# A change to a kernel

A Trainium2 kernel in raw Bass. Each change is traced through the code before it is run; then its result is given, and at the end why.

## The inputs

From the reference program:

~~~python
kernel_name = 'mk_seq_preln_d1_jaxref_r8_2e1bd5'
_drawn_inputs = setup_inputs
def setup_inputs(seed: int=0):
    np.random.seed(seed)
    _w = jnp.asarray
    def _L0_attn_setup():
        import math
        import jax, jax.numpy as jnp
        import numpy as np
        H = 16
        EPS = 1e-06
        def _rmsnorm(x, w):
            xf = x.astype(jnp.float32)
            y = xf * jax.lax.rsqrt(jnp.mean(xf * xf, axis=-1, keepdims=True) + EPS)
            return (y * w).astype(x.dtype)
        key = jax.random.key(seed)
        ks = jax.random.split(key, 4)
        B, S, D = (4, 192, 256)
        return {'x': jax.random.normal(ks[0], (B, S, D), jnp.float32), 'w_qkv': jax.random.normal(ks[1], (D, 3 * D), jnp.float32) * (1.0 / math.sqrt(D)), 'b_qkv': jnp.zeros((3 * D,), jnp.float32), 'q_ln_w': jnp.ones((D,), jnp.float32), 'k_ln_w': jnp.ones((D,), jnp.float32), 'w_out': jax.random.normal(ks[2], (D, D), jnp.float32) * (1.0 / math.sqrt(D)), 'b_out': jnp.zeros((D,), jnp.float32)}
    _L0_attn_in = _L0_attn_setup()
    def _L0_ffn_setup():
        import jax, jax.numpy as jnp
        import numpy as np
        HIDDEN = 256
        INTER = 688
        LUT_SIZE = 16
        def _ghost_linear(x, idx, lut):
            w = lut[idx]
            return jnp.einsum('bsh,oh->bso', x, w)
        key = jax.random.key(seed)
        k_x, k_lut, k_g, k_u, k_d = jax.random.split(key, 5)
        x = jax.random.normal(k_x, (2, 512, HIDDEN), dtype=jnp.float32)
        lut = jax.random.normal(k_lut, (LUT_SIZE,), dtype=jnp.float32) * 0.02
        gate_idx = jax.random.randint(k_g, (INTER, HIDDEN), 0, LUT_SIZE, dtype=jnp.int32)
        up_idx = jax.random.randint(k_u, (INTER, HIDDEN), 0, LUT_SIZE, dtype=jnp.int32)
        down_idx = jax.random.randint(k_d, (HIDDEN, INTER), 0, LUT_SIZE, dtype=jnp.int32)
        return {'x': x, 'lut': lut, 'gate_idx': gate_idx, 'up_idx': up_idx, 'down_idx': down_idx}
    _L0_ffn_in = _L0_ffn_setup()
    _d = {'L0_attn_x': _L0_attn_in['x'], 'L0_attn_w_qkv': _L0_attn_in['w_qkv'], 'L0_attn_b_qkv': _L0_attn_in['b_qkv'], 'L0_attn_q_ln_w': _L0_attn_in['q_ln_w'], 'L0_attn_k_ln_w': _L0_attn_in['k_ln_w'], 'L0_attn_w_out': _L0_attn_in['w_out'], 'L0_attn_b_out': _L0_attn_in['b_out'], 'L0_ffn_lut': _L0_ffn_in['lut'], 'L0_ffn_gate_idx': _L0_ffn_in['gate_idx'], 'L0_ffn_up_idx': _L0_ffn_in['up_idx'], 'L0_ffn_down_idx': _L0_ffn_in['down_idx']}
    _x0 = _d['L0_attn_x']
    _d['L0_attn_x'] = jax.random.normal(jax.random.fold_in(jax.random.key(seed), 1), (4, 1024, 256), dtype=_x0.dtype)
    del _x0
    return _d
def setup_inputs(seed=0):
    import zlib
    import numpy as np
    out = dict(_drawn_inputs(seed))
    spreads = {'L0_attn_b_qkv': (0.0, 0.1),
     'L0_attn_q_ln_w': (1.0, 0.6),
     'L0_attn_k_ln_w': (1.0, 0.587),
     'L0_attn_b_out': (0.0, 0.1)}
    factors = {}
    for name, (base, spread) in spreads.items():
        noise = np.random.default_rng([zlib.crc32(name.encode()), seed]).standard_normal(out[name].shape)
        drawn = base * np.exp(spread * noise) if base else spread * noise
        out[name] = jnp.asarray(drawn.astype(out[name].dtype))
    for name, factor in factors.items():
        out[name] = (out[name] * factor).astype(out[name].dtype)
    return out
~~~

## The kernel

This version passes the check below. Parts that the changes do not touch are left out, as marked.

~~~python
import struct
from contextlib import ExitStack
import concourse.bass as bass
from concourse import mybir
F32 = mybir.dt.float32
F32R = mybir.dt.float32r
BF16 = mybir.dt.bfloat16
I32 = mybir.dt.int32
ALU = mybir.AluOpType
ACT = mybir.ActivationFunctionType
AX_X = mybir.AxisListType.X
P = 128
BANK = 512
MASKED = -1.0e30
LEAST = -3.0e38
TWO_ONES = struct.unpack("<f", struct.pack("<I", 0x3F803F80))[0]
class Tally:
    def __init__(self, eng):
        self.eng, self.seen = eng, {}
    def __call__(self, sem, by=1):
        name = sem.name
        self.seen[name] = (sem, self.seen.get(name, (sem, 0))[1] + by)
        return self.seen[name][1]
    def count(self, sem):
        return self.seen.get(sem.name, (sem, 0))[1]
    def settle(self):
        self.eng.drain()
        for sem, n in self.seen.values():
            self.eng.sem_inc(sem, -n)
        self.seen = {}
def layer_kernel(nc, x, w_qkv, b_qkv, q_ln_w, k_ln_w, w_out, b_out, lut, gate_idx, up_idx, down_idx, out):
    B, S, D = x.shape
    H = 16
    HD = D // H
    INTER = gate_idx.shape[0]
    NLUT = lut.shape[0]
    KD = D // P
    RT = S // P
    GH = 4
    NG = H // GH
    QC = 256
    NQC = S // QC
    NTERM = 6
    Q_PART = [0, 0, 0, 1, 1, 2]
    K_PART = [0, 1, 2, 0, 1, 0]
    KROWS = NTERM * HD
    SROWS = KROWS + 3
    OC = (INTER + P - 1) // P
    OCP = OC * P
    LAST = INTER - (OC - 1) * P
    WCOLS = 2 * KD * OCP + OC * D
    UP0, DOWN0 = KD * OCP, 2 * KD * OCP
    NCH = WCOLS // BANK
    LUTB = NCH // (B - 1)
    assert NCH % (B - 1) == 0 and RT == 8 and KD == 2 and D == 256
    CH = 512
    NCHUNK = B * S // CH
    TC = CH // P
    UNITS = [(qc, kt) for qc in range(NQC) for kt in range(2 * qc + 2)]
    NU = len(UNITS)
    CHUNK_END = {UNITS.index((qc, 2 * qc + 1)): qc for qc in range(NQC)}
    def is_diag(l):
        qc, kt = UNITS[l]
        return kt >= 2 * qc
    def width(l):
        qc, kt = UNITS[l]
        return P if kt == 2 * qc + 1 else QC
    FILLS = [
        [(0, 0, 128, 0, True), (2, 0, 384, 128, True)],
# ... lines 70 to 73 left out
        [(7, 0, 512, 0, False)],
        [(4, 512, 128, 0, True), (6, 512, 384, 128, True)],
        [(7, 512, 512, 0, True)],
        [(1, 0, 256, 0, True), (5, 512, 256, 256, True)],
    ]
    NF = len(FILLS) * GH
    FILL_UNITS = 12
    PER = NF // FILL_UNITS
    ORDER = []
    for t in range(RT + 1):
        if t < RT:
            ORDER += [("X", t), ("QK", t)]
        if t:
            ORDER.append(("T", t - 1))
    STATS_UNIT = FILL_UNITS
    def place_jobs(nxt):
        jobs = {u: [] for u in range(NG * NU)}
        for t, u in enumerate([0, 0, 1, 2, 3, 5, 6, 7]):
            jobs[u].append(("V", t))
        taken = set()
        for g in range(NG):
            for l, qc in CHUNK_END.items():
                u = NU * g + l + 3
                if u < NG * NU:
                    jobs[u].append(("C", g, qc))
                    taken.add(u)
            if g < NG - 1 or nxt:
                jobs[NU * g + FILL_UNITS + 1].append(("N", (g + 1) % NG))
                taken.add(NU * g + FILL_UNITS + 1)
        if nxt:
            free = [u for u in range(STATS_UNIT + 3, 3 * NU - 6) if u not in taken]
            for u, job in zip(free, ORDER, strict=False):
                jobs[u].append(job)
            assert len(free) >= len(ORDER)
        g0 = (NG - 1) * NU
        for u, job in [(5, ("OT", 0)), (6, ("OP", 0)), (7, ("OP", 1)), (9, ("OT", 1)), (10, ("OP", 2)),
                       (11, ("OP", 3)), (15, ("OT", 2)), (16, ("OP", 4)), (17, ("OP", 5))]:
            jobs[g0 + u].append(job)
        return jobs
    TAIL = [("C", NG - 1, NQC - 1), ("OT", 3), ("OP", 6), ("OP", 7)]
    with ExitStack() as ctx:
        def sb(name, shape, dt=F32):
            return ctx.enter_context(nc.sbuf_tensor(name, shape, dt))
        def sem(name):
            return ctx.enter_context(nc.semaphore(name))
# ... lines 119 to 125 left out
        ones3 = sb("ones3", [3, P], BF16)
        lut_sb = sb("lut_sb", [P, NLUT])
        xin = sb("xin", [P, RT, D])
        xn = sb("xn", [P, 2, D])
# ... lines 130 to 140 left out
        mdiag = sb("mdiag", [P, GH * RT])
        mfull = sb("mfull", [P, GH * RT])
        mrow = sb("mrow", [P, GH * RT])
        mrest = sb("mrest", [P, 2, GH * RT])
        mcut = sb("mcut", [P, 3, GH * RT], BF16)
        mcutT = sb("mcutT", [P, P], BF16)
        oT = sb("oT", [P, 2, QC])
        rden = sb("rden", [P, 2, GH])
        attn = sb("attn", [P, RT, D])
        attnT = sb("attnT", [P, 2, KD, P])
        xres = sb("xres", [P, 2, D])
        x2t = sb("x2t", [P, 2, D])
        idxT = sb("idxT", [P, WCOLS], BF16)
        wlook = sb("wlook", [P, WCOLS])
        picked = sb("picked", [P, 3, BANK])
        tick = sb("tick", [P, 8])
        with ExitStack() as attention:
            def sba(name, shape, dt=F32):
                return attention.enter_context(nc.sbuf_tensor(name, shape, dt))
            sqj = sba("sqj", [P, 2, D], BF16)
            qkraw = sba("qkraw", [P, 2, 2 * D])
            qkn = sba("qkn", [P, 2 * D])
            parts = sba("parts", [P, 3, 4, S], BF16)
            rest = sba("rest", [P, 2, BANK])
            qs = [sba(f"qs{g}", [P, GH, S], BF16) for g in range(NG)]
            ks = [sba(f"ks{g}", [P, GH, S], BF16) for g in range(NG)]
            vaug = sba("vaug", [P, RT, H, 32])
        whi = sb("whi", [P, WCOLS], F32R)
        wlo = sb("wlo", [P, WCOLS], F32R)
        xTh = sb("xTh", [P, 2, KD, CH], F32R)
        xTl = sb("xTl", [P, 2, KD, CH], F32R)
        hhi = sb("hhi", [P, OC, CH], F32R)
        hlo = sb("hlo", [P, OC, CH], F32R)
        parts_dram = nc.dram_tensor("parts_scratch", (3, 4, P, S), BF16, kind="Internal").ap()
        x2_dram = nc.dram_tensor("x2_scratch", (B * S, D), F32, kind="Internal").ap()
        sc = ctx.enter_context(nc.psum_tensor("sc", [P, 2, GH, QC], F32))
        mx = ctx.enter_context(nc.psum_tensor("mx", [P, 2, BANK], F32))
        ov = ctx.enter_context(nc.psum_tensor("ov", [P, BANK], F32))
        ms = ctx.enter_context(nc.psum_tensor("ms", [P, BANK], F32))
        scf = sc[:].rearrange("p a h q -> p (a h q)")
        MISC = [ms[:, :]] + [scf[:, BANK * i:BANK * (i + 1)] for i in range(3)]
# ... lines 182 to 185 left out
        idx_cast, idx_bank, idx_bank_free = sem("idx_cast"), sem("idx_bank"), sem("idx_bank_free")
        xin_used = sem("xin_used")
        xn_ready, xn_free = sem("xn_ready"), sem("xn_free")
        misc_free = [sem(f"misc_free{i}") for i in range(4)]
        misc_act, misc_dve = sem("misc_act"), sem("misc_dve")
        var_ready, rstd_ready = sem("var_ready"), sem("rstd_ready")
        ss_ready, rs_ready, qkn_ready = sem("ss_ready"), sem("rs_ready"), sem("qkn_ready")
        p1_ready, r1_ready, p2_ready, rest_free = sem("p1_ready"), sem("r1_ready"), sem("p2_ready"), sem("rest_free")
        parts_ready, parts_stored = sem("parts_ready"), sem("parts_stored")
        stack_ready = [sem(f"stack_ready{g}") for g in range(NG)]
        stack_free = sem("stack_free")
        fill_ready, fill_free = sem("fill_ready"), sem("fill_free")
        mcut_ready, mcutT_ready = sem("mcut_ready"), sem("mcutT_ready")
        shift_ready = sem("shift_ready")
        sc_ready = sem("sc_ready")
        exp_full, exp_diag, masked = sem("exp_full"), sem("exp_diag"), sem("masked")
        av_done, oT_ready = sem("av_done"), sem("oT_ready")
        xres_in = [sem("xres_in0"), sem("xres_in1")]
        x2_ready = sem("x2_ready")
        x2_stored = [sem("x2_stored0"), sem("x2_stored1")]
        picked_ready, picked_free, lut_done = sem("picked_ready"), sem("picked_free"), sem("lut_done")
        dve_self, pool_self = sem("dve_self"), sem("pool_self")
        f_x2_in = [sem("f_x2_in0"), sem("f_x2_in1")]
        f_x2_used = sem("f_x2_used")
        f_w_ready, f_w_hi = sem("f_w_ready"), sem("f_w_hi")
        stacks_read = sem("stacks_read")
        f_xn_ready = sem("f_xn_ready")
        f_tr_ready, f_xhi_ready, f_xT_ready = sem("f_tr_ready"), sem("f_xhi_ready"), sem("f_xT_ready")
        f_gu_ready, f_silu_ready, f_gu_free, f_h_ready = sem("f_gu_ready"), sem("f_silu_ready"), sem("f_gu_free"), sem("f_h_ready")
        f_y_ready, f_y_free, f_out_ready = sem("f_y_ready"), sem("f_y_free"), sem("f_out_ready")
        f_stored = [sem("f_stored0"), sem("f_stored1")]
# ... lines 217 to 229 left out
        GB = [scf[:, 0:BANK], scf[:, BANK:2 * BANK]]
        UB = [scf[:, 2 * BANK:3 * BANK], scf[:, 3 * BANK:4 * BANK]]
        YB = [mx[:, 0, :], mx[:, 1, :]]
        TB = [ov[:, :], ms[:, :]]
        block = ctx.enter_context(nc.Block())
        @block.sync
        def _(sp):
# ... lines 237 to 248 left out
            def parts_out():
                for half in range(2):
                    sp.wait_ge(parts_ready, n(parts_ready))
                    cols = slice(half * S // 2, (half + 1) * S // 2)
                    sp.dma_start(parts_dram[:, :, :, cols].rearrange("i a p s -> p i a s"),
                                 parts[:, :, :, cols]).then_inc(parts_stored, 16)
                sp.wait_ge(parts_stored, n(parts_stored, 32))
            def stack(g):
                p0 = (g % 2) * (GH * HD)
                for dst, half, terms in ((qs[g], g // 2, Q_PART), (ks[g], 2 + g // 2, K_PART)):
                    for j, part in enumerate(terms):
                        sp.dma_start(dst[HD * j:HD * (j + 1), :, :],
                                     parts_dram[part, half, p0:p0 + GH * HD, :].rearrange("(h d) s -> d h s", h=GH)
                                     ).then_inc(stack_ready[g], 16)
            def shift(g):
                sp.wait_ge(mcutT_ready, n(mcutT_ready))
                for i in range(3):
                    sp.dma_start(qs[g][KROWS + i:KROWS + i + 1, :, :].rearrange("p h (t n) -> p (h t) n", n=P),
                                 mcutT[32 * i:32 * (i + 1), :]).then_inc(shift_ready, 16)
# ... lines 268 to 271 left out
            shift(0)
            def body(b, nxt):
                if nxt:
                    sp.wait_ge(xin_used, n(xin_used))
# ... lines 276 to 279 left out
                shift(2)
                if nxt:
                    sp.wait_ge(stack_free, n(stack_free))
                    parts_out()
                    stack(0)
                shift(3)
                if nxt:
                    sp.wait_ge(stack_free, n(stack_free))
                    stack(1)
                    sp.wait_ge(stack_free, n(stack_free))
                    stack(2)
                else:
                    sp.wait_ge(stack_free, n(stack_free, NG - 1))
                r0 = b * S
                for t in range(2):
                    sp.dma_start(xres[:, t, :], x_flat[bass.ds(r0 + t * P, P), :]).then_inc(xres_in[t], 16)
                for t in range(RT):
                    if t == 4 and nxt:
                        shift(0)
                    sp.wait_ge(x2_ready, n(x2_ready))
# ... lines 300 to 313 left out
            def ffn_pair(i, more):
                for c in range(2):
                    r0 = (2 * i + c) * CH
                    for t in range(TC):
                        sp.wait_ge(f_out_ready, n(f_out_ready))
                        sp.dma_start(out_flat[bass.ds(r0 + t * P, P), :], yt[:, t % 2, :]).then_inc(f_stored[t % 2], 16)
                    if more:
                        sp.wait_ge(f_x2_used, n(f_x2_used))
                        sp.dma_start(x2f[:, c], x2_dram[bass.ds(r0 + 2 * CH, CH), :].rearrange("(t p) d -> p t d", p=P)
                                     ).then_inc(f_x2_in[c], 16)
                n.settle()
            with sp.Fori(0, NCHUNK // 2 - 1) as i:
                ffn_pair(i, True)
            ffn_pair(NCHUNK // 2 - 1, False)
        @block.gpsimd
        def _(pool):
            n = Tally(pool)
            nc.gpsimd.memset(ident[:, :], 0.0).then_inc(pool_self, 1)
            pool.wait_ge(pool_self, 1)
            nc.gpsimd.affine_select(out=ident[:, :], in_=ident[:, :], compare_op=ALU.not_equal, fill=1.0, base=0,
                                    pattern=[[-1, P]], channel_multiplier=1).then_inc(pool_self, 1)
            pool.wait_ge(pool_self, 2)
            nc.gpsimd.tensor_copy(identb[:, :], ident[:, :])
            nc.gpsimd.memset(causal[:, :], 0.0).then_inc(pool_self, 1)
            pool.wait_ge(pool_self, 3)
            tri = causal[:, BANK - P:]
            nc.gpsimd.affine_select(out=tri, in_=tri, compare_op=ALU.is_ge, fill=MASKED, base=0,
                                    pattern=[[-1, P]], channel_multiplier=1)
            nc.gpsimd.memset(minus_half[:, :], -0.5)
            nc.gpsimd.memset(tick[:, :], 0.0)
            pool.drain().then_inc(made, 1)
            def last_part(t):
                pool.wait_ge(p2_ready, n(p2_ready))
                r = rest[:, t % 2, :].rearrange("p (a r) -> p a r", a=4)
                cols = slice(t * P, (t + 1) * P)
                nc.gpsimd.tensor_tensor(parts[:, 2, :, cols], r, parts[:, 1, :, cols],
                                        ALU.subtract).then_inc(rest_free, 1)
                if t % (RT // 2) == RT // 2 - 1:
                    pool.drain().then_inc(parts_ready, 1)
            def roots_of_rows(m):
                pool.wait_ge(var_ready, n(var_ready))
                nc.gpsimd.tensor_tensor(rstd[:, 0:m], var[:, 0:m], minus_half[:, 0:m], ALU.pow).then_inc(rstd_ready, 1)
            def roots_of_qk(t):
                pool.wait_ge(ss_ready, n(ss_ready))
                nc.gpsimd.tensor_scalar(sse[:, t % 2, :], ss[:, t % 2, :], D * 1e-6, None, ALU.add).then_inc(pool_self, 1)
                pool.wait_ge(pool_self, n(pool_self))
                nc.gpsimd.tensor_tensor(rs[:, t % 2, :], sse[:, t % 2, :], minus_half[:, 0:2],
                                        ALU.pow).then_inc(rs_ready, 1)
            pool.sem_inc(pool_self, -3)
            roots_of_rows(RT)
            for kind, t in ORDER:
                if kind == "QK":
                    roots_of_qk(t)
                elif kind == "T":
                    last_part(t)
            nc.gpsimd.memset(vaug[:, :, :, :].rearrange("p t h c -> p (t h c)"), 0.0).then_inc(pool_self, 1)
            pool.wait_ge(pool_self, n(pool_self))
            nc.gpsimd.memset(vaug[:, :, :, HD:HD + 1], 1.0).then_inc(vaug_made, 1)
            nc.gpsimd.memset(wlook[:, :], 0.0)
            n.settle()
            def body(b, nxt):
                jobs = place_jobs(nxt)
                step = 0
                for u in range(NG * NU):
                    l = u % NU
                    if is_diag(l):
                        pool.wait_ge(exp_diag, n(exp_diag))
                        p = probs[:, u % 2, :, 0:P]
                        nc.gpsimd.affine_select(out=p, in_=p, compare_op=ALU.is_ge, fill=0.0, base=0,
                                                pattern=[[0, GH], [1, P]], channel_multiplier=-1).then_inc(masked, 1)
                    for job in jobs[u - 1] if u else []:
                        if job[0] == "T":
                            last_part(job[1])
                        elif job[0] == "QK":
                            roots_of_qk(job[1])
                    if nxt and u == STATS_UNIT + 1:
                        roots_of_rows(RT)
                    if nxt and FILL_UNITS <= l < FILL_UNITS + 6:
                        for _ in range(2):
                            i = step % LUTB
                            pool.wait_ge(picked_ready, n(picked_ready))
                            w = wlook[:, bass.ds((b * LUTB + i) * BANK, BANK)]
                            nc.gpsimd.tensor_tensor(w, w, picked[:, step % 3, :], ALU.add).then_inc(picked_free, 1)
                            step += 1
                n.settle()
            with pool.Fori(0, B - 1) as b:
                body(b, True)
            body(B - 1, False)
            pool.drain().then_inc(lut_done, 1)
            roots_of_rows(TC)
            n.settle()
            with pool.Fori(0, NCHUNK // 2 - 1) as i:
                roots_of_rows(TC)
                roots_of_rows(TC)
                n.settle()
            roots_of_rows(TC)
        @block.scalar
        def _(act):
            n = Tally(act)
            def x_part(t):
                act.wait_ge(misc_act, n(misc_act))
                k = bank()
                nc.scalar.copy(xnT[:, :, t * P:(t + 1) * P],
                               MISC[k][:, 0:D].rearrange("p (k r) -> p k r", k=KD)).then_inc(misc_free[k], 1)
            def qk_part(t):
                act.wait_ge(misc_act, n(misc_act))
                k = bank()
                nc.scalar.copy(qkraw[:, t % 2, :], MISC[k])
                nc.scalar.activation(sqj[:, 0, :], MISC[k][:, 0:D], ACT.Square, accum_out=ss[:, t % 2, 0:1])
                nc.scalar.activation(sqj[:, 1, :], MISC[k][:, D:], ACT.Square,
                                     accum_out=ss[:, t % 2, 1:2]).then_inc(ss_ready, 1)
                nc.scalar.copy(tick[0:1, 5:6], tick[0:1, 4:5]).then_inc(misc_free[k], 1)
            def t_part(t):
                act.wait_ge(misc_act, n(misc_act))
                k = bank()
                nc.scalar.copy(parts[:, 0, :, t * P:(t + 1) * P],
                               MISC[k].rearrange("p (a r) -> p a r", a=4)).then_inc(p1_ready, 1)
            def second_part(t):
                act.wait_ge(r1_ready, n(r1_ready))
                nc.scalar.copy(parts[:, 1, :, t * P:(t + 1) * P],
                               rest[:, t % 2, :].rearrange("p (a r) -> p a r", a=4)).then_inc(p2_ready, 1)
            turn = [0]
            NB = 4
            def bank():
                k = turn[0] % NB
                turn[0] += 1
                return k
            def skip():
                turn[0] += 1
            IDX = [(src, oc * P, min(P, INTER - oc * P), D) for src in (gate_idx, up_idx) for oc in range(OC)]
            IDX += [(down_idx, hb * P, P, INTER) for hb in range(KD)]
            def load_indices(m):
                src, r0, rows, wide = IDX[m]
                if m >= 2:
                    act.wait_ge(idx_used, n(idx_used))
                act.dma_start(idx_i[0:rows, m % 2, 0:wide], src[r0:r0 + rows, :]).then_inc(idx_in[m % 2], 16)
            load_indices(0)
            load_indices(1)
            act.wait_ge(made, 1)
            for kind, t in ORDER:
                if kind == "X":
                    x_part(t)
                elif kind == "QK":
                    qk_part(t)
                else:
                    t_part(t)
                    second_part(t)
            for m in range(2, len(IDX)):
                load_indices(m)
            act.wait_ge(vaug_made, 1)
            n.settle()
            def body(b, nxt):
                nonlocal NB
                NB = 1
                jobs = place_jobs(nxt)
                def out_chunk(u):
                    act.wait_ge(av_done, u + 1)
                    c = u // NU * NQC + CHUNK_END[u % NU]
                    nc.scalar.copy(oT[:, c % 2, :], ov[:, 0:QC]).then_inc(oT_ready, 1)
                def job_part(job):
                    kind = job[0]
                    if kind == "V":
                        act.wait_ge(misc_act, n(misc_act))
                        nc.scalar.copy(vaug[:, job[1], :, 0:HD],
                                       ms[:, 0:D].rearrange("p (h c) -> p h c", h=H)).then_inc(misc_free[0], 1)
                    elif kind == "X":
                        x_part(job[1])
                    elif kind == "QK":
                        qk_part(job[1])
                    elif kind == "T":
                        t_part(job[1])
                    elif kind == "OT":
                        act.wait_ge(misc_act, n(misc_act))
                        nc.scalar.copy(attnT[:, :, :, :].rearrange("p t k r -> p (t k r)"),
                                       ms[:, :]).then_inc(misc_free[0], 1)
                for u in range(NG * NU):
                    l = u % NU
                    if u >= 2:
                        if (l - 2) % NU in CHUNK_END:
                            out_chunk(u - 2)
                        act.wait_ge(av_done, u - 1)
                    n(av_done)
                    act.wait_ge(sc_ready, n(sc_ready))
                    w = width(l)
                    s = sc[:, u % 2, :, 0:w]
                    p = probs[:, u % 2, :, 0:w]
                    nc.scalar.activation(p, s, ACT.Exp).then_inc(exp_diag if is_diag(l) else exp_full, 1)
                    for job in jobs[u - 1] if u else []:
                        if job[0] == "T":
                            second_part(job[1])
                    for job in jobs[u]:
                        job_part(job)
                out_chunk(NG * NU - 1)
                for job in TAIL:
                    job_part(job)
                n.settle()
            with act.Fori(0, B - 1) as b:
                body(b, True)
            body(B - 1, False)
            def x_high(c, p):
                act.wait_ge(f_tr_ready, n(f_tr_ready))
                nc.scalar.copy(xTh[:, c, :, 2 * p * P:2 * (p + 1) * P].rearrange("p k (t r) -> p t k r", t=2),
                               TB[p].rearrange("p (t k r) -> p t k r", t=2, k=KD)).then_inc(f_xhi_ready, 1)
            act.wait_ge(lut_done, 1)
            act.wait_ge(stacks_read, 1)
            nc.scalar.copy(whi[:, :], wlook[:, :]).then_inc(f_w_hi, 1)
            for p in range(2):
                x_high(0, p)
            n.settle()
            def ffn_pair(more):
                for c in range(2):
                    for oc in range(OC):
                        act.wait_ge(f_gu_ready, n(f_gu_ready))
                        nc.scalar.activation(silu[:, oc % 2, :], GB[oc % 2], ACT.Silu).then_inc(f_silu_ready, 1)
                        if oc in (2, 4) and (more or c == 0):
                            x_high(1 - c, oc // 2 - 1)
                n.settle()
            with act.Fori(0, NCHUNK // 2 - 1) as i:
                ffn_pair(True)
            ffn_pair(False)
        @block.vector
        def _(dve):
            n = Tally(dve)
            def own():
                nc.vector.engine_nop().then_inc(dve_self, 1)
                dve.wait_ge(dve_self, n(dve_self))
            def signal(s):
                nc.vector.engine_nop().then_inc(s, 1)
            nc.vector.memset(ones3[:, :], 1.0)
# ... lines 543 to 551 left out
            def row_stats(rows):
                for t, row in enumerate(rows):
                    nc.vector.bn_stats(stats[:, t, :], row)
                own()
                for t in range(len(rows)):
                    nc.vector.bn_aggr(mv[:, t, :], stats[:, t, :])
                own()
                nc.vector.tensor_scalar(var[:, 0:len(rows)], mv[:, 0:len(rows), 1], 1e-5, None, ALU.add).then_inc(var_ready, 1)
            def normed(to, row, t):
                return nc.vector.tensor_scalar(to, row, mv[:, t, 0:1], rstd[:, t:t + 1], ALU.subtract, ALU.mult)
            def batch_stats():
                dve.wait_ge(x_in, n(x_in, 16))
                row_stats([xin[:, t, :] for t in range(RT)])
            def norm_tile(t):
                if t == 0:
                    dve.wait_ge(rstd_ready, n(rstd_ready))
                dve.wait_ge(xn_free, n(xn_free))
                normed(xn[:, t % 2, :], xin[:, t, :], t).then_inc(xn_ready, 1)
                if t == RT - 1:
                    signal(xin_used)
            def qk_norm(t):
                dve.wait_ge(rs_ready, n(rs_ready))
                for i in range(2):
                    last = nc.vector.scalar_tensor_tensor(
                        out=qkn[:, i * D:(i + 1) * D], in0=qkraw[:, t % 2, i * D:(i + 1) * D],
                        scalar=rs[:, t % 2, i:i + 1], in1=lnw[:, i * D:(i + 1) * D], op0=ALU.mult, op1=ALU.mult)
                last.then_inc(qkn_ready, 1)
            def t_part(t):
                dve.wait_ge(rest_free, n(rest_free))
                dve.wait_ge(p1_ready, n(p1_ready))
                k = bank()
                nc.vector.tensor_tensor(rest[:, t % 2, :].rearrange("p (a r) -> p a r", a=4),
                                        MISC[k].rearrange("p (a r) -> p a r", a=4),
                                        parts[:, 0, :, t * P:(t + 1) * P], ALU.subtract).then_inc(misc_free[k], 1)
                signal(r1_ready)
                if t + 1 < RT:
                    qk_norm(t + 1)
# ... lines 589 to 615 left out
            def n_part():
                dve.wait_ge(misc_dve, n(misc_dve))
                k = bank()
                nc.vector.tensor_copy(mcutT[0:96, :], MISC[k][0:96, 0:P // 2].bitcast(BF16)).then_inc(misc_free[k], 1)
                signal(mcutT_ready)
            turn = [0]
            NB = 4
            def bank():
                k = turn[0] % NB
                turn[0] += 1
                return k
# ... lines 627 to 653 left out
            IDX = []
# ... lines 655 to 661 left out
            for m, (rows, blocks) in enumerate(IDX):
                wide = INTER if m >= 2 * OC else D
                dve.wait_ge(idx_in[m % 2], n(idx_in[m % 2], 16))
                nc.vector.tensor_copy(idx_bf[0:rows, 0:wide], idx_i[0:rows, m % 2, 0:wide]).then_inc(idx_cast, 1)
                if m + 2 < len(IDX):
                    signal(idx_used)
                for col, cols, prt, k in blocks:
                    seq += 1
# ... lines 670 to 676 left out
            NB = 1
            n_part()
            dve.sem_inc(picked_free, 3)
            for i in range(2):
                dve.sem_inc(x2_stored[i], 16)
            n.settle()
            def body(b, nxt):
                jobs = place_jobs(nxt)
                step = 0
                def job_part(job):
                    kind = job[0]
                    if kind == "T":
                        t_part(job[1])
                    elif kind == "N":
                        n_part()
                    elif kind == "C":
                        _, g, qc = job
                        dve.wait_ge(misc_dve, n(misc_dve))
                        o = ms[:, 0:2 * P].rearrange("p (t h c) -> p t h c", t=2, h=GH)
                        nc.vector.reciprocal(rden[:, :, :], o[:, :, :, HD])
                        own()
                        nc.vector.tensor_tensor(
                            attn[:, 2 * qc:2 * qc + 2, g * GH * HD:(g + 1) * GH * HD].rearrange("p t (h c) -> p t h c", h=GH),
                            o[:, :, :, 0:HD], rden[:, :, :].unsqueeze(3).broadcast_to([P, 2, GH, HD]),
                            ALU.mult).then_inc(misc_free[0], 1)
                    elif kind == "OP":
                        t = job[1]
                        dve.wait_ge(x2_stored[t % 2], n(x2_stored[t % 2], 16))
                        dve.wait_ge(xres_in[t % 2], n(xres_in[t % 2], 16))
                        dve.wait_ge(misc_dve, n(misc_dve))
                        nc.vector.tensor_tensor(x2t[:, t % 2, :], ms[:, 0:D], xres[:, t % 2, :],
                                                ALU.add).then_inc(misc_free[0], 1)
                        signal(x2_ready)
                for u in range(NG * NU):
                    g, l = divmod(u, NU)
                    for job in jobs[u - 1] if u else []:
                        job_part(job)
                    for job in jobs[u - 2] if u >= 2 else []:
                        if job == ("QK", 0):
                            qk_norm(0)
                    if l < FILL_UNITS and (nxt or g < NG - 1):
                        for f in range(PER * l, PER * (l + 1)):
                            fill_part(f)
                        if l == FILL_UNITS - 1:
                            cut_maxima()
                    if nxt and u == STATS_UNIT:
                        batch_stats()
                    for job in jobs.get(u + 1, []):
                        if job[0] == "X":
                            norm_tile(job[1])
                    if nxt and FILL_UNITS <= l < FILL_UNITS + 6:
                        for _ in range(2):
                            i, j = step % LUTB, step // LUTB
                            dve.wait_ge(picked_free, n(picked_free))
                            nc.vector.tensor_scalar(picked[:, step % 3, :], idxT[:, bass.ds((b * LUTB + i) * BANK, BANK)],
                                                    float(j), lut_sb[:, j:j + 1], ALU.is_equal,
                                                    ALU.mult).then_inc(picked_ready, 1)
                            step += 1
                for job in jobs[NG * NU - 1] + TAIL:
                    job_part(job)
                n.settle()
            with dve.Fori(0, B - 1) as b:
                body(b, True)
            body(B - 1, False)
            for i in range(2):
                dve.wait_ge(x2_stored[i], n(x2_stored[i], 16))
            dve.wait_ge(lut_done, 1)
            signal(stacks_read)
            signal(f_x2_used)
            signal(f_x2_used)
            def chunk_stats(c):
                dve.wait_ge(f_x2_in[c], n(f_x2_in[c], 16))
                row_stats([x2f[:, c, t, :] for t in range(TC)])
            def norm_rows(c):
                dve.wait_ge(rstd_ready, n(rstd_ready))
                for t in range(TC):
                    normed(xnf[:, t, :], x2f[:, c, t, :], t).then_inc(f_xn_ready, 1)
            def x_low(c, p):
                dve.wait_ge(f_xhi_ready, n(f_xhi_ready))
                cols = slice(2 * p * P, 2 * (p + 1) * P)
                nc.vector.tensor_tensor(xTl[:, c, :, cols].rearrange("p k (t r) -> p t k r", t=2),
                                        TB[p].rearrange("p (t k r) -> p t k r", t=2, k=KD),
                                        xTh[:, c, :, cols].rearrange("p k (t r) -> p t k r", t=2).bitcast(F32),
                                        ALU.subtract).then_inc(f_xT_ready, 1)
            for i in range(2):
                dve.sem_inc(f_stored[i], 16)
            chunk_stats(0)
            norm_rows(0)
# ... lines 765 to 769 left out
            def ffn_pair(more):
                for c in range(2):
                    ahead = more or c == 0
                    for oc in range(OC):
                        if ahead and oc == 0:
                            chunk_stats(1 - c)
                        if ahead and oc == 1:
                            norm_rows(1 - c)
                        dve.wait_ge(f_silu_ready, n(f_silu_ready))
# ... lines 779 to 782 left out
                        nc.vector.tensor_tensor(hlo[:, oc, :], hf[:, oc % 2, :], hhi[:, oc, :].bitcast(F32),
                                                ALU.subtract).then_inc(f_h_ready, 1)
                        if ahead and oc in (2, 4):
                            x_low(1 - c, oc // 2 - 1)
                    for t in range(TC):
# ... lines 788 to 801 left out
        def _(pe):
            n = Tally(pe)
            def misc_turn(k):
                pe.wait_ge(misc_free[k], n(misc_free[k]))
                return MISC[k]
            turn = [0]
            NB = 4
            def bank():
                k = turn[0] % NB
                turn[0] += 1
                return k
            xnT_at = {}
            def evacuated(k):
                pe.wait_ge(misc_free[k], n.count(misc_free[k]) + 1)
            def transpose_rows(t):
                k = bank()
                m = misc_turn(k)
                pe.wait_ge(xn_ready, n(xn_ready))
                for h in range(KD):
                    last = nc.tensor.transpose(m[:, h * P:(h + 1) * P], xn[:, t % 2, h * P:(h + 1) * P], ident[:, :])
                last.then_inc(misc_act, 1)
                xnT_at[t] = k
            def project(t, c0, c1, done):
                k = bank()
                m = misc_turn(k)
                w = c1 - c0
                nc.tensor.matmul(m[:, 0:w], ones3[:, :], bias[:, c0:c1], start=True, stop=False)
                for h in range(KD):
                    last = nc.tensor.matmul(m[:, 0:w], xnT[:, h, t * P:(t + 1) * P], wqkv[:, h, c0:c1],
                                            start=False, stop=h == KD - 1)
                    if h == 0 and done is None:
                        last.then_inc(xn_free, 1)
                last.then_inc(misc_act, 1)
            def qk(t):
                evacuated(xnT_at[t])
                project(t, 0, 2 * D, None)
            def transpose_qk(t):
                k = bank()
                m = misc_turn(k)
                pe.wait_ge(qkn_ready, n(qkn_ready))
                for a in range(4):
                    last = nc.tensor.transpose(m[:, a * P:(a + 1) * P], qkn[:, a * P:(a + 1) * P], ident[:, :])
                last.then_inc(misc_act, 1)
            def fill(f, g):
                pe.wait_ge(fill_free, n(fill_free))
                h, pieces = f // len(FILLS), FILLS[f % len(FILLS)]
                for qt, k0, w, col, _ in pieces:
                    last = nc.tensor.matmul(mx[:, f % 2, col:col + w], qs[g][0:KROWS, h, qt * P:(qt + 1) * P],
                                            ks[g][0:KROWS, h, k0:k0 + w], start=True, stop=True)
                last.then_inc(fill_ready, 1)
            def transpose_maxima():
                k = bank()
                m = misc_turn(k)
                pe.wait_ge(mcut_ready, n(mcut_ready))
                nc.tensor.transpose(m[0:96, 0:P // 2].bitcast(BF16), mcut[:, :, :].rearrange("p a c -> p (a c)"),
                                    identb[:, :]).then_inc(misc_dve, 1)
            def scores(g, l, u):
                qc, kt = UNITS[l]
                w = width(l)
                q0 = (qc + 1) * QC - w
                if l == 0:
                    pe.wait_ge(shift_ready, n(shift_ready, 48))
                for h in range(GH):
                    last = nc.tensor.matmul(sc[:, u % 2, h, 0:w], ks[g][0:SROWS, h, kt * P:(kt + 1) * P],
                                            qs[g][0:SROWS, h, q0:q0 + w], start=True, stop=True)
                last.then_inc(sc_ready, 1)
# ... lines 868 to 879 left out
            for m in range(2 * OC + KD):
                pe.wait_ge(idx_cast, m + 1)
                blocks = KD if m < 2 * OC else OC
                rows = LAST if m < 2 * OC and m % OC == OC - 1 else P
                for kb in range(blocks):
                    cols = LAST if m >= 2 * OC and kb == OC - 1 else P
                    if seq >= 2:
                        pe.wait_ge(idx_bank_free, seq - 1)
# ... lines 888 to 892 left out
            for f in range(NF):
                fill(f, 0)
            NB, turn[0] = 1, 0
            transpose_maxima()
# ... lines 897 to 899 left out
            def body(b, nxt):
                jobs = place_jobs(nxt)
                total = NG * NU
                def job_part(job):
                    kind = job[0]
                    if kind == "V":
                        project(job[1], 2 * D, 3 * D, misc_act)
                    elif kind == "X":
                        transpose_rows(job[1])
                    elif kind == "QK":
                        qk(job[1])
                    elif kind == "T":
                        if job[1] == 0:
                            pe.wait_ge(stack_ready[NG - 1], n(stack_ready[NG - 1], 2 * NTERM * 16))
                        transpose_qk(job[1])
                    elif kind == "N":
                        transpose_maxima()
                    elif kind == "C":
                        _, g, qc = job
                        m = misc_turn(bank())
                        for i in range(2):
                            last = nc.tensor.transpose(m[:, i * P:(i + 1) * P],
                                                       oT[:, (g * NQC + qc) % 2, i * P:(i + 1) * P], ident[:, :])
                        last.then_inc(misc_dve, 1)
                    elif kind == "OT":
                        m = misc_turn(bank())
                        for i in range(2):
                            for k in range(KD):
                                last = nc.tensor.transpose(m[:, (i * KD + k) * P:(i * KD + k + 1) * P],
                                                           attn[:, 2 * job[1] + i, k * P:(k + 1) * P], ident[:, :])
                        last.then_inc(misc_act, 1)
                    elif kind == "OP":
                        m = misc_turn(bank())
                        nc.tensor.matmul(m[:, 0:D], ones3[:, :], bias[:, 3 * D:], start=True, stop=False)
                        for k in range(KD):
                            last = nc.tensor.matmul(m[:, 0:D], attnT[:, job[1] % 2, k, :], wout[:, k, :],
                                                    start=False, stop=k == KD - 1)
                        last.then_inc(misc_dve, 1)
                for u in range(total):
                    g, l = divmod(u, NU)
                    if l < FILL_UNITS and (nxt or g < NG - 1):
                        nextg = (g + 1) % NG
                        if l == 0 and not (nextg == NG - 1 and nxt):
                            pe.wait_ge(stack_ready[nextg], n(stack_ready[nextg], 2 * NTERM * 16))
                        for f in range(PER * l, PER * (l + 1)):
                            fill(f, nextg)
                    for job in jobs[u]:
                        job_part(job)
                    if is_diag(l):
                        pe.wait_ge(masked, n(masked))
                    else:
                        pe.wait_ge(exp_full, n(exp_full))
                    if u + 2 < total:
                        scores((u + 2) // NU, (u + 2) % NU, u + 2)
                    elif nxt:
                        scores(0, (u + 2) % NU, u + 2)
                    if g == 0 and u < 8:
                        evacuated(0)
                    qc, kt = UNITS[l]
                    if kt == 0 and u > 0:
                        pe.wait_ge(oT_ready, n(oT_ready))
                    w = width(l)
                    for h in range(GH):
                        last = nc.tensor.matmul(ov[32 * h:32 * (h + 1), QC - w:QC],
                                                vaug[:, kt, g * GH + h, :], probs[:, u % 2, h, 0:w],
                                                start=kt == 0, stop=kt == 2 * qc + 1)
                        if h == 0 and l == NU - 3:
                            last.then_inc(stack_free, 1)
                    last.then_inc(av_done, 1)
                pe.wait_ge(oT_ready, n(oT_ready))
                for job in TAIL:
                    job_part(job)
                n.settle()
            with pe.Fori(0, B - 1) as b:
                body(b, True)
            body(B - 1, False)
            pe.wait_ge(fill_free, 2)
            pe.wait_ge(misc_free[0], 1)
            def transpose_pair(c, p):
                for i in range(2):
                    t = 2 * p + i
                    pe.wait_ge(f_xn_ready, n(f_xn_ready))
                    for k in range(KD):
                        last = nc.tensor.transpose(TB[p][:, (i * KD + k) * P:(i * KD + k + 1) * P],
                                                   xnf[:, t, k * P:(k + 1) * P], ident[:, :])
                last.then_inc(f_tr_ready, 1)
# ... lines 986 to 988 left out
            pe.wait_ge(f_xT_ready, n(f_xT_ready, 2))
            pe.sem_inc(f_gu_free, 2)
            pe.sem_inc(f_y_free, 2)
            n.settle()
            def weight(at, width, high):
                return (whi if high else wlo)[:, at:at + width]
            def ffn_pair(more):
                for c in range(2):
                    ahead = more or c == 0
                    for oc in range(OC):
                        pe.wait_ge(f_gu_free, n(f_gu_free))
                        for col0, dst in ((0, GB[oc % 2]), (UP0, UB[oc % 2])):
                            terms = [(k, wh, xh) for k in range(KD) for wh, xh in ((1, 1), (0, 1), (1, 0))]
                            for i, (k, wh, xh) in enumerate(terms):
                                last = nc.tensor.matmul(dst, weight(col0 + k * OCP + oc * P, P, wh), (xTh if xh else xTl)[:, c, k, :],
                                                        start=i == 0, stop=i == len(terms) - 1)
                        last.then_inc(f_gu_ready, 1)
                        if ahead and oc in (1, 3):
                            transpose_pair(1 - c, oc // 2)
                    for p in range(TC // 2):
                        for pieces in (range(OC - 1), range(OC - 1, OC)):
                            for i in range(2):
# ... lines 1011 to 1013 left out
                                for oc in pieces:
                                    if t == 0:
                                        pe.wait_ge(f_h_ready, n(f_h_ready))
                                    for j, (hh, wh) in enumerate(((1, 1), (0, 1), (1, 0))):
                                        last = nc.tensor.matmul(YB[i][:, 0:D], (hhi if hh else hlo)[:, oc, t * P:(t + 1) * P],
                                                                weight(DOWN0 + oc * D, D, wh), start=oc == 0 and j == 0,
                                                                stop=oc == OC - 1 and j == 2)
                                if OC - 1 in pieces:
                                    last.then_inc(f_y_ready, 1)
# ... lines 1023 to 1028 left out
_INS = ['L0_attn_x', 'L0_attn_w_qkv', 'L0_attn_b_qkv', 'L0_attn_q_ln_w', 'L0_attn_k_ln_w', 'L0_attn_w_out',
        'L0_attn_b_out', 'L0_ffn_lut', 'L0_ffn_gate_idx', 'L0_ffn_up_idx', 'L0_ffn_down_idx']
def kernel(**inputs):
# ... lines 1032 to 1037 left out
    for name in _INS:
        a = _np.ascontiguousarray(inputs[name])
        arrays[f"in_{name}_dram"] = a
        args.append(nc.dram_tensor(f"in_{name}_dram", a.shape, _mybir.dt.from_np(a.dtype), kind="ExternalInput").ap())
    shape = inputs['L0_attn_x'].shape
    args.append(nc.dram_tensor("out_0_dram", shape, _mybir.dt.float32, kind="ExternalOutput").ap())
# ... lines 1044 to 1047 left out
~~~

## The check

Each version is built for the chip and then run in the instruction-level simulator with its race detector on. The run must end, and the outputs must be finite and agree with the reference within bounds. A version can fail by a data race, a semaphore race, a deadlock, NaN or inf, wrong values, a read of memory that it has not written, or a refusal by the build. The simulator fills memory that was never written with NaN and refuses most reads of bytes that still belong to an earlier tile.

## Change 1, to the kernel above

~~~diff
--- before.py
+++ after.py
@@ -86,6 +86,8 @@
         if t:
             ORDER.append(("T", t - 1))
     STATS_UNIT = FILL_UNITS
+    LUT_PER = NLUT * LUTB // (NG * sum(not is_diag(l) for l in range(NU)))
+    assert LUT_PER * NG * sum(not is_diag(l) for l in range(NU)) == NLUT * LUTB
     def place_jobs(nxt):
         jobs = {u: [] for u in range(NG * NU)}
         for t, u in enumerate([0, 0, 1, 2, 3, 5, 6, 7]):
@@ -153,7 +155,6 @@
         idxT = sb("idxT", [P, WCOLS], BF16)
         wlook = sb("wlook", [P, WCOLS])
         picked = sb("picked", [P, 3, BANK])
-        tick = sb("tick", [P, 8])
         with ExitStack() as attention:
             def sba(name, shape, dt=F32):
                 return attention.enter_context(nc.sbuf_tensor(name, shape, dt))
@@ -198,7 +199,7 @@
         mcut_ready, mcutT_ready = sem("mcut_ready"), sem("mcutT_ready")
         shift_ready = sem("shift_ready")
         sc_ready = sem("sc_ready")
-        exp_full, exp_diag, masked = sem("exp_full"), sem("exp_diag"), sem("masked")
+        exp_done, exp_diag, masked = sem("exp_done"), sem("exp_diag"), sem("masked")
         av_done, oT_ready = sem("av_done"), sem("oT_ready")
         xres_in = [sem("xres_in0"), sem("xres_in1")]
         x2_ready = sem("x2_ready")
@@ -340,7 +341,6 @@
             nc.gpsimd.affine_select(out=tri, in_=tri, compare_op=ALU.is_ge, fill=MASKED, base=0,
                                     pattern=[[-1, P]], channel_multiplier=1)
             nc.gpsimd.memset(minus_half[:, :], -0.5)
-            nc.gpsimd.memset(tick[:, :], 0.0)
             pool.drain().then_inc(made, 1)
             def last_part(t):
                 pool.wait_ge(p2_ready, n(p2_ready))
@@ -388,8 +388,8 @@
                             roots_of_qk(job[1])
                     if nxt and u == STATS_UNIT + 1:
                         roots_of_rows(RT)
-                    if nxt and FILL_UNITS <= l < FILL_UNITS + 6:
-                        for _ in range(2):
+                    if nxt and not is_diag(l):
+                        for _ in range(LUT_PER):
                             i = step % LUTB
                             pool.wait_ge(picked_ready, n(picked_ready))
                             w = wlook[:, bass.ds((b * LUTB + i) * BANK, BANK)]
@@ -410,6 +410,8 @@
         @block.scalar
         def _(act):
             n = Tally(act)
+            def signal(s):
+                act.drain().then_inc(s, 1)
             def x_part(t):
                 act.wait_ge(misc_act, n(misc_act))
                 k = bank()
@@ -422,7 +424,7 @@
                 nc.scalar.activation(sqj[:, 0, :], MISC[k][:, 0:D], ACT.Square, accum_out=ss[:, t % 2, 0:1])
                 nc.scalar.activation(sqj[:, 1, :], MISC[k][:, D:], ACT.Square,
                                      accum_out=ss[:, t % 2, 1:2]).then_inc(ss_ready, 1)
-                nc.scalar.copy(tick[0:1, 5:6], tick[0:1, 4:5]).then_inc(misc_free[k], 1)
+                signal(misc_free[k])
             def t_part(t):
                 act.wait_ge(misc_act, n(misc_act))
                 k = bank()
@@ -497,7 +499,7 @@
                     w = width(l)
                     s = sc[:, u % 2, :, 0:w]
                     p = probs[:, u % 2, :, 0:w]
-                    nc.scalar.activation(p, s, ACT.Exp).then_inc(exp_diag if is_diag(l) else exp_full, 1)
+                    nc.scalar.activation(p, s, ACT.Exp).then_inc(exp_done, 1)
                     for job in jobs[u - 1] if u else []:
                         if job[0] == "T":
                             second_part(job[1])
@@ -724,8 +726,8 @@
                     for job in jobs.get(u + 1, []):
                         if job[0] == "X":
                             norm_tile(job[1])
-                    if nxt and FILL_UNITS <= l < FILL_UNITS + 6:
-                        for _ in range(2):
+                    if nxt and not is_diag(l):
+                        for _ in range(LUT_PER):
                             i, j = step % LUTB, step // LUTB
                             dve.wait_ge(picked_free, n(picked_free))
                             nc.vector.tensor_scalar(picked[:, step % 3, :], idxT[:, bass.ds((b * LUTB + i) * BANK, BANK)],
@@ -941,20 +943,27 @@
                         nextg = (g + 1) % NG
                         if l == 0 and not (nextg == NG - 1 and nxt):
                             pe.wait_ge(stack_ready[nextg], n(stack_ready[nextg], 2 * NTERM * 16))
-                        for f in range(PER * l, PER * (l + 1)):
-                            fill(f, nextg)
+                        fills = list(range(PER * l, PER * (l + 1)))
+                    else:
+                        fills = []
+                    def some_fills(k):
+                        for _ in range(min(k, len(fills))):
+                            fill(fills.pop(0), nextg)
+                    some_fills(1)
                     for job in jobs[u]:
                         job_part(job)
+                    pe.wait_ge(exp_done, n(exp_done))
                     if is_diag(l):
-                        pe.wait_ge(masked, n(masked))
-                    else:
-                        pe.wait_ge(exp_full, n(exp_full))
+                        pe.sem_inc(exp_diag, 1)
                     if u + 2 < total:
                         scores((u + 2) // NU, (u + 2) % NU, u + 2)
                     elif nxt:
                         scores(0, (u + 2) % NU, u + 2)
+                    some_fills(1)
                     if g == 0 and u < 8:
                         evacuated(0)
+                    if is_diag(l):
+                        pe.wait_ge(masked, n(masked))
                     qc, kt = UNITS[l]
                     if kt == 0 and u > 0:
                         pe.wait_ge(oT_ready, n(oT_ready))
@@ -966,6 +975,7 @@
                         if h == 0 and l == NU - 3:
                             last.then_inc(stack_free, 1)
                     last.then_inc(av_done, 1)
+                    some_fills(PER)
                 pe.wait_ge(oT_ready, n(oT_ready))
                 for job in TAIL:
                     job_part(job)
~~~

### Trace

1. Hunks in order.
- `LUT_PER` and an assert are added. They touch NLUT, LUTB, NG and `is_diag`.
- The `tick` buffer is removed.
- `exp_full` is renamed `exp_done`.
- The Pool memset of `tick` is removed.
- The Pool LUT loop now runs on units with `not is_diag(l)`, `LUT_PER` steps each. It touches `wlook`, `picked`, `picked_ready` and `picked_free`.
- ACT gains `signal`, a drain with an increment.
- `qk_part` releases `misc_free[k]` through `signal`.
- The Exp always increments `exp_done`.
- The DVE LUT loop gets the same new condition.
- PE: the fills are split around the unit (`mx`, `fill_free`). PE waits on `exp_done`, increments `exp_diag` by `sem_inc`, and waits on `masked` after `scores`.
- PE: `some_fills(PER)` follows the AV matmuls.

2. Constants. S=1024, QC=256, NQC=4, so NU=2+4+6+8=20.
- Diagonal units: l=0,1,4,5,10,11,18,19 (8). Non-diagonal: 12.
- OC=6, OCP=768, WCOLS=3072+1536=4608, NCH=9, LUTB=3.
- LUT_PER=16*3//(4*12)=1, and 1*4*12=48=16*3, so the assert holds.
- The old loop made 4*6*2=48 steps, the same total. Step 0 gives i=0, j=0. Step 25 gives i=1, j=8. Step 47 gives i=2, j=15, inside `lut_sb`.

3. `tick` and the drain. All three uses of `tick` (allocation, memset, copy) go, and no wait went with them; `pool.drain().then_inc(made, 1)` stays. Does `misc_free[k]` still follow the three reads of `MISC[k]`? The Trainium skill, "PSUM — Partial Sum Buffer", states that a standalone barrier belongs on a drain, which waits for the engine to go idle. The copy and both Squares are complete when the increment fires. The count stays one per `qk_part`.

4. `exp_done` counts. ACT increments it 80 times per body. PE waits `n(exp_done)` at every u, reaching 80, and `n.settle()` subtracts 80. Does the subtraction collide with ACT's increments of the next body? ACT's Exp of the next u=0 needs `sc_ready`, which PE gives at u=78 of the present body through `scores(0, ...)`. ACT reaches the next body only after its TAIL job `("OT", 3)` and its own settle. PE may still be in `("OP", 7)` then, so the count may read 81 before the subtraction of 80 and 1 after it. PE is the only waiter and has passed its waits, so the first wait of the new body still needs that Exp.

5. Can ACT run ahead of PE's `exp_done` wait? Exp u+1 needs `sc_ready` from `scores` at u-1 and `av_done >= u`, so it can finish before PE's wait at u. All increments come from ACT in order, so the value u+1 still means Exp u is complete. `scores(u+2)` overwrites `sc[:, u % 2]` only after that wait, which closes the PSUM hazard.

6. `pe.sem_inc(exp_diag, 1)`. The same page warns that a sequencer increment is no completion signal for earlier engine work. What must it signal here? Only that ACT's Exp has finished, which `pe.wait_ge(exp_done, n(exp_done))` directly in front of it establishes. Pool's `affine_select` touches `probs[:, u % 2, :, 0:P]`. The earlier reader is AV u-2, ordered by `act.wait_ge(av_done, u - 1)` before the Exp. The chain above is what closes it.

7. `exp_diag` across the loop edge. PE increments it 32 times per body and Pool waits 32 times. Can an increment outrun a Pool wait? At a diagonal u PE increments and then stops at `pe.wait_ge(masked, n(masked))`. The next increment therefore comes after Pool's select u, which follows Pool's wait. At the edge, PE's first increment of the new body may precede Pool's settle (33, then 1). The old code had ACT in that position. Pool's next wait `>= 1` needs that increment in either order.

8. `masked`. AV u reads `probs` after `pe.wait_ge(masked, ...)` on diagonal units and after `exp_done` on the others. The count stays 32. `scores` needs the `sc` bank free and not the mask, so it may precede the mask.

9. Fills. With nine entries in FILLS (lines 70 to 73 are partly unseen), NF=36 and PER=3. At l=0, f=0 comes before the jobs, f=1 after `scores`, f=2 after AV. At l=11 the fills are f=33, 34, 35, and `some_fills(PER)` empties the list. The order is unchanged and each fill keeps `pe.wait_ge(fill_free, ...)`. With an empty list `nextg` is never read. `fill_part` and `cut_maxima` are left out.

10. A cycle through late fills? DVE at unit u does `jobs[u - 1]` first, then waits for fills 3l to 3l+2. PE reaches the third fill of u after its jobs[u], `exp_done`, `masked` and `oT_ready`. Does any of these need DVE past its fills of u?
- jobs[u] on PE needs `misc_free[0]`, released by DVE's `jobs[u - 1]`, which precedes those fills.
- Exp u follows ACT's jobs[u-1].
- `norm_tile` for jobs[u+1] runs after DVE's fills of u, and PE needs it only at u+1.
- `qk_norm(t + 1)` sits inside `t_part`, in the jobs part of an earlier unit.
- `evacuated(0)` at u<8 follows V jobs released by ACT.
- `masked` at u needs Pool at unit u, which is step 11.

11. LUT against the mask. Pool at diagonal u must first finish the LUT steps of earlier non-diagonal units. Take u=4. Pool needs `picked_ready` from DVE's units 2 and 3. DVE's unit 3 needs fills 9 to 11, which PE issues in unit 3, before its `masked` wait at u=4. At u=10 the same holds for unit 9, and at u=18 unit 17 has no fills.
- In reverse, DVE's `picked_free` wait has three credits, so step s needs Pool's add s-3, in an earlier unit.
- Pool there may wait on `ss_ready` or `p2_ready` for jobs[u-1], or on `var_ready` at u=13. DVE gives `var_ready` at u=12, and `r1_ready` at the top of unit u, before its LUT step. No cycle forms.
- Slot `step % 3` is rewritten only after that add. Bank i=step%3 of `wlook` is updated by Pool in place, each Q7 core on its own partitions, and step s+3 is chained through `picked_free` and `picked_ready`.

12. Stack release. The fills read `qs[nextg][0:KROWS]` at l≤11. `stack_free` at l=17 and the N job at l=13 come later. The shift DMA writes rows KROWS and above.

13. Weighing. The counts balance, no cycle was found, and every moved access keeps its wait. The riskiest new access is Pool's `affine_select` on `probs`, now released by `pe.sem_inc(exp_diag, 1)`, and `pe.wait_ge(exp_done, n(exp_done))` closes it. A semaphore race reported on that relay is the remaining possibility. The version is forecast to pass.

Verdict before the run: it passes the check (chance of passing: 72 in 100).

### Result

The version deadlocked.

~~~text
DeadlockException: Deadlock detected!
simulate(): machine quiescent with 19 timeline(s) still parked — deadlock:
  core 0 I-1023: parked on SemWait { wait: SyncWait { sync_type: semaphore, id: 121, ant_name: Some("misc_act"), wait_mode: sem_ge_imm, wait_value: Some(6), wait_reg: None }, receive_overhead_ns: 8 }
  core 0 I-141: parked on SemWait { wait: SyncWait { sync_type: semaphore, id: 142, ant_name: Some("mcutT_ready"), wait_mode: sem_ge_imm, wait_value: Some(1), wait_reg: None }, receive_overhead_ns: 0 }
  core 0 I-2184: parked on SemWait { wait: SyncWait { sync_type: semaphore, id: 139, ant_name: Some("fill_ready"), wait_mode: sem_ge_imm, wait_value: Some(15), wait_reg: None }, receive_overhead_ns: 7 }
[cut]
~~~

## Trying a fix

The printed part, cut after three waits and without PE's, shows a cycle in unit 4. DVE's `fill_ready` >= 15 is for f=14, the third fill of l=4. ACT's `misc_act` >= 6 is for the sixth V job, at u=5. SP's `mcutT_ready` only follows. At u=4, PE's job is `("C", 0, 0)`, not V. `evacuated(0)` therefore waits for C's release of `misc_free[0]`, which DVE gives at its unit 5, after the fills of unit 4. `some_fills(PER)`, placed behind that wait, holds f=14 back; the old order issued all fills first. Step 10 took the release for ACT's. A repair must stop this wait demanding a DVE release. Waiting only in V units keeps the new fill order; u=3 already covers V4, and no V job shares a unit with C.

~~~diff
--- before.py
+++ after.py
@@ -961,5 +961,5 @@
                         scores(0, (u + 2) % NU, u + 2)
                     some_fills(1)
-                    if g == 0 and u < 8:
+                    if any(job[0] == "V" for job in jobs[u]):
                         evacuated(0)
                     if is_diag(l):
~~~

At u=4 PE now goes on to `masked`, the AV matmuls and f=14, so DVE reaches C in its unit 5 and frees `misc_free[0]` for the next V job. Each V tile is still awaited in its own unit, before any AV reads it. `evacuated` adds nothing to the tally, so counts stay. The other C units have no such wait. What remains is a second fault hidden behind the deadlock, perhaps on the `exp_diag` relay; a pass is likely. Chance of passing: 82 in 100.

The patched version passed the check.

The run confirms that PE's wait at u=4 closed the cycle; the patched version was not run on a chip. The patch cures the fault: it drops one wait that no V tile needed and gives up neither the spread fills nor the later mask wait. "DVE's `fill_ready`" rests on a left-out line, in `fill_part`, so this owner is only likely. The printed messages show only the side of the cycle that waits on `fill_ready`; PE's wait was read from the code. Nor does a repair have to change that wait, as the try says: issuing f=14 in front of `evacuated(0)` would break the cycle as well (not run).

## Why change 1 failed

The rule comes from the code: no engine may wait for a release that lies behind a signal it has yet to give. Before the change, all three fills of a unit came before `evacuated(0)`, so DVE could always get past its fills to the C job.

These waits are unsatisfiable on any schedule, so a chip would hang too (not run).

The trace in hindsight. Step 10 asked the right question and closed it with a false line: "`evacuated(0)` at u<8 follows V jobs released by ACT." It assumed that every unit below 8 has a V job and never listed `jobs[u]` for those units, although the printed list `[0, 0, 1, 2, 3, 5, 6, 7]` skips 4.

The first bullet of step 10 knew that DVE runs a job one unit late. It applied that only to the wait at the start of the next job, not to `evacuated(0)`, which waits for the job of the same unit. The bullet is also too wide: after a V, X, QK or OT job the release of `misc_free[0]` is ACT's, not DVE's, though that closes no cycle here.

Step 11 took u=4 but examined only the `masked` wait. "No cycle was found" in step 13 rests on step 10. The counts NU=20, LUT_PER=1 and PER=3 stand, and the patched version passed with them unchanged.

To carry over. When a producer's signal is moved later in a loop body, list every wait it now stands behind and name, trip by trip from the job table, which engine and line releases that wait. A condition by range such as `u < 8` can cover a trip whose releaser is the engine waiting for the moved signal.
